# A change to a kernel

A Trainium2 kernel in Tile. Each change is traced through the code before it is run; then its result is given, and at the end why.

## The inputs

From the reference program:

~~~python
kernel_name = 'mk_audio_tower_d1_tok_aud1d512_400009'
~~~

The reference program's inputs, by name, type and shape:

~~~text
x: float32 [32, 160000]
L0_attn_W_Q: float32 [8, 512, 64]
L0_attn_W_K: float32 [8, 512, 64]
L0_attn_W_V: float32 [8, 512, 64]
L0_attn_W_G: float32 [512, 512]
L0_attn_W_O: float32 [512, 512]
L0_attn_gn_weight: float32 [512]
L0_attn_gn_bias: float32 [512]
L0_ffn_W: float32 [256, 512]
L0_ffn_B_param: float32 [256, 512]
L0_ffn_attn_cos: float32 [256, 512]
L0_ffn_attn_sin: float32 [256, 512]
L0_ffn_proj_cos_w: float32 [512, 256]
L0_ffn_proj_sin_w: float32 [512, 256]
~~~

## The kernel

This version passes the check below. Parts that the changes do not touch are left out, as marked.

~~~python
import heapq
import math
from contextlib import ExitStack
import numpy as np
import concourse.bass as bass
import concourse.tile as tile
from concourse import mybir
from concourse._compat import with_exitstack
from concourse.masks import make_identity
F32 = mybir.dt.float32
I32 = mybir.dt.int32
I16 = mybir.dt.int16
AF = mybir.ActivationFunctionType
ALU = mybir.AluOpType
AX = mybir.AxisListType
PSUM = bass.MemoryType.PSUM
DRAM = bass.MemoryType.DRAM
P = 128
HOP = 512
H, DH = 8, 64
NF = 256
LUT = 4096
NC4 = HOP // P
EPS = 1e-5
SHARE = dict(rows=5.0, copy=2.5, norm=11.0, turn=0.7, rotary=4.2, scores=6.4, exps=1.5, head=3.5,
             pair=0.8, gate=3.5, silu=0.8, group=7.0, affine=5.0)
TIMES = dict(rows=3, copy=5, norm=2, turn=4, rotary=4, scores=4, exps=1, head=8, pair=4, gate=1,
             silu=1, group=1, affine=1)
WHOLE = sum(SHARE[k] * TIMES[k] for k in SHARE)
RING = 8
UNITS = 32
SLOT = 24
HALF = SLOT // 2
STARTS = (0, 2, 4, *range(6, 35))
AFF = -985.0
SLACK, PATIENT, QUICK = 800.0, 18000, (2, 32)
FROM, TO, LEAD, NARROW = -900.0, -899.0, 8.0, 2
NT = 3
TWO_PI32 = float(np.float32(2.0 * np.pi))
ANG = TWO_PI32 / LUT
PI32 = TWO_PI32 / 2.0
TO_IDX = float(np.float32(LUT / (2.0 * np.pi)))
RSQRT_SEED = 0x5F3759DF
DMA_NS = 500.0
class Plan:
    WAIT = 300.0
    LAND = 2500.0
    OWN = 0.8
    def __init__(self):
        self.ops = []
        self.other = {}
        self.wait = []
        self.slack = self.WAIT
    def add(self, key, eng, dur, fn, r=(), w=(), other=None):
        if other:
            self.other[len(self.ops)] = other
        self.wait.append(self.slack)
        self.ops.append((key, eng, dur, fn, tuple(r), tuple(w)))
    def named(self, name):
        return {x for o in self.ops for x in (*o[4], *o[5]) if x[0] == name}
# ... lines 61 to 77 left out
    def emit(self):
        ops = self.ops
        after = [[] for _ in ops]
# ... lines 81 to 110 left out
        while left:
# ... lines 112 to 137 left out
            for j in after[i]:
                same = ops[j][1] == e and e != "SP"
                at[j] = max(at[j], end + (0.0 if same else self.wait[i]))
                count[j] -= 1
                if count[j] == 0:
# ... lines 143 to 145 left out
def tile_audio_tower(ctx: ExitStack, tc: tile.TileContext, t: dict, out: bass.AP):
    nc = tc.nc
    n_seq, S = t["frames"].shape[0], t["frames"].shape[3]
    STEP = (S - 1) // NT
    N = S - STEP * (NT - 1)
    assert STEP + 1 == N <= P
    ROW0 = [i * STEP for i in range(NT)]
    N_X, N_IX, N_TRIG, N_HOT, N_PA = 2, 5, 5, 4, 4
    const = ctx.enter_context(tc.tile_pool(name="const", bufs=1))
    psum = ctx.enter_context(tc.tile_pool(name="psum", bufs=1, space=PSUM))
    dram = ctx.enter_context(tc.tile_pool(name="dram", bufs=1, space=DRAM))
    ident = const.tile([P, P], F32, name="ident")
    make_identity(nc, ident)
    xT_d = dram.tile([P, NC4, n_seq * S], F32, name="xT_d")
    sums_d = dram.tile([NF // UNITS, 2, n_seq, UNITS, S], F32, name="sums_d")
    f_d = dram.tile([NF // UNITS, P, 2, NC4, UNITS], F32, name="f_d")
    wv_d = dram.tile([NC4, P, HOP], F32, name="wv_d")
    h_d = dram.tile([n_seq, S, HOP], F32, name="h_d")
    class Buffers:
        def __init__(self, name, pool, psum, n_rows=2):
# ... lines 166 to 170 left out
            def sb(key, *shape):
                return pool.tile([P, *shape], F32, name=f"{name}_{key}")
# ... lines 173 to 182 left out
            self.xnT = sb("xnT", NC4, S)
# ... lines 184 to 201 left out
            self.st = sb("st", NT, nc.vector.BN_STATS_DIM)
# ... lines 203 to 207 left out
        def k(self, key, *i):
            return (self.name, key, *i)
        def banks(self, *i):
            return [self.k("W", x) for x in i]
        def every(self, key, n):
            return [self.k(key, x) for x in range(n)]
        def load(self, plan, key, src, r=()):
            i = self.n_ring % self.n_rows
            self.n_ring += 1
            plan.add(key, "SP", DMA_NS, lambda: nc.sync.dma_start(self.ring[i], src), r,
                     (self.k("ring", i),))
            return i
    def copy(plan, key, eng, n, dst, src, r, w):
        if eng == "ACT":
            plan.add(key, eng, 220 + 0.833 * n, lambda: nc.scalar.copy(dst, src), r, w)
        else:
            plan.add(key, eng, 160 + 1.042 * n, lambda: nc.vector.tensor_copy(dst, src), r, w,
                     (220 + 0.833 * n, lambda: nc.scalar.copy(dst, src)))
    def rsqrt(plan, key, val, r, u, kv, kr, ku, early):
        def seed():
            nc.vector.tensor_scalar(
                u.bitcast(I32), val.bitcast(I32), 1, None, ALU.logical_shift_right
            )
            nc.vector.tensor_scalar(
                r.bitcast(I32), u.bitcast(I32), -1.0, float(RSQRT_SEED), ALU.mult, ALU.add
            )
        def newton():
            for _ in range(3):
                nc.vector.scalar_tensor_tensor(u, r, -0.5, r, ALU.mult, ALU.mult)
                nc.vector.tensor_tensor(u, u, val, ALU.mult)
                nc.vector.scalar_tensor_tensor(r, u, 1.5, r, ALU.add, ALU.mult)
        def patient():
            for _ in range(3):
                nc.gpsimd.tensor_tensor(u, r, r, ALU.mult)
                nc.gpsimd.tensor_tensor(u, u, val, ALU.mult)
                nc.gpsimd.tensor_scalar(u, u, -0.5, 1.5, ALU.mult, ALU.add)
                nc.gpsimd.tensor_tensor(r, r, u, ALU.mult)
# ... lines 245 to 251 left out
            def stats(i=i):
                nc.vector.bn_stats(x.st[:N, i, :], x.h[:N, i, :])
                nc.vector.bn_aggr(x.mv[:N, i, :], x.st[:N, i, :])
# ... lines 255 to 271 left out
    def transposed(plan, key, x):
        for c in range(NC4):
            def go(c=c):
                for i in range(NT):
                    nc.tensor.transpose(
                        x.W[:, c, ROW0[i] : ROW0[i] + N], x.h[:N, i, c * P : (c + 1) * P],
                        ident[:N, :N],
                    )
            plan.add(key, "PE", 400, go, x.rows_of, x.banks(c))
    def rows(plan, key, x, lhsT, src, r, order=range(NT), src_r=(), banks=(0, 1, 2)):
        for c in range(NC4):
            k = x.load(plan, key, src[c], src_r)
            for to, i in zip(banks, order):
                plan.add(
                    key, "PE", 970,
                    lambda c=c, i=i, k=k, to=to: nc.tensor.matmul(
                        x.W[:N, to, :], lhsT[:, c, ROW0[i] : ROW0[i] + N], x.ring[k],
                        start=(c == 0), stop=(c == NC4 - 1)
                    ),
                    (*r, x.k("ring", k)), x.banks(to),
                )
    def columns(plan, key, x, bank, src, y=None):
        y = y or x
        k = x.load(plan, key, src)
        w = x.ring[k].rearrange("p (c n) -> p c n", n=P)
        for c in range(NC4):
            plan.add(
                key, "PE", 600,
                lambda c=c: nc.tensor.matmul(y.W[:, bank, :S], w[:, c, :], x.xnT[:, c, :],
                                             start=(c == 0), stop=(c == NC4 - 1)),
                (x.k("xnT"), x.k("ring", k)), y.banks(bank),
            )
    def attention(plan, keys, sq, x, eng, swap_m=None, early=False, quick=False):
        done = [0.0]
        plan.slack = plan.WAIT if early else SLACK
        def step(stage=None):
            if stage:
                done[0] += SHARE[stage]
            return keys(done[0] / WHOLE)
        def residual(key, load):
            for i in range(NT):
                f0 = 1 if i and not load else 0
                d, s = h_d[sq, ROW0[i] + f0 : ROW0[i] + N, :], x.h[f0:N, i, :]
                if load:
                    plan.add(key, "SP", DMA_NS, lambda d=d, s=s: nc.sync.dma_start(s, d),
                             (("h_d", sq),), x.rows_of)
                else:
                    plan.add(key, "SP", DMA_NS, lambda d=d, s=s: nc.sync.dma_start(d, s),
                             x.rows_of, (("h_d", sq),))
        hs, probs, room, us = x.rows_of, x.probs, x.room, x.every("u", 2)
# ... lines 322 to 366 left out
                def go(i=i, b=b, y=y):
                    for a in range(2):
                        nc.tensor.matmul(
                            y.W[:N, b + a, :S], qk[a * DH : a * DH + DH, 0, ROW0[i] : ROW0[i] + N],
                            qk[a * DH : a * DH + DH, 1, :], start=True, stop=True)
# ... lines 372 to 386 left out
        key = step("exps")
        for a0 in (0, H // 2):
            def exps(a0=a0):
                if eng == "DVE":
                    nc.scalar.activation(x.prob[:N, a0 : a0 + H // 2], x.prob[:N, a0 : a0 + H // 2],
                                         AF.Exp)
                for a in range(a0, a0 + H // 2):
                    for i in range(NT if eng == "ACT" else 0):
                        nc.scalar.activation(x.prob[:N, a, i, :], x.prob[:N, a, i, :], AF.Exp,
                                             accum_out=x.sm[:N, i, a : a + 1])
                if a0:
                    nc.scalar.activation(x.lu[:1, 0:1], x.lu[:1, 0:1], AF.Silu)
# ... lines 399 to 408 left out
        for hd in range(H):
            key = step("head")
            a, d = hd, hd % 2
            y, y3 = x.sets[-1 - hd % len(x.sets)], x.sets[hd // 2 % len(x.sets)]
            plan.add(key, "SP", DMA_NS,
                     lambda hd=hd, d=d: nc.sync.dma_start(x.dec[d], t["decay"][hd]),
                     (), (us[d],))
            for jj in range(NT):
                j = NT - 1 - jj
                def go(a=a, jj=jj, j=j, y=y):
                    for i in range(NT):
                        nc.tensor.transpose(
                            y.W[:N, jj, ROW0[i] : ROW0[i] + N],
                            x.prob[:N, a, i, ROW0[j] : ROW0[j] + N], ident[:N, :N],
                        )
                plan.add(key, "PE", 400, go, (probs[a],), y.banks(jj))
            def decayed(a=a, d=d, y=y):
                window = x.dec[d][:N].rearrange("p (a s) -> p a s", a=1)
                w3 = bass.AP(
                    tensor=window.tensor, offset=window.offset,
                    ap=[list(window.ap[0]), [STEP, NT], [1, S]],
                )
                nc.vector.tensor_tensor(x.prob[:N, a], y.W[:N, :NT, :S], w3, ALU.mult)
            plan.add(key, "DVE", 1150, decayed, (us[d], *y.banks(0, 1, 2)),
                     (probs[a],))
            if hd % 2 == 0:
                continue
            for jj in range(NT):
                def go(g=hd // 2, jj=jj, y3=y3):
                    for b in range(2):
                        nc.tensor.matmul(
                            y3.W[b * DH : (b + 1) * DH, 3, :S],
                            x.v[:N, jj, g, b * DH : (b + 1) * DH],
                            x.prob[:N, 2 * g + b, jj, :], start=(jj == 0), stop=(jj == NT - 1))
                plan.add(key, "PE", 650, go, (*probs[hd - 1 : hd + 1], hs[hd // 2]), y3.banks(3))
            plan.add(step("pair"), "DVE", 550,
                     lambda g=hd // 2, y3=y3: nc.vector.tensor_copy(x.yT[:, g, :], y3.W[:, 3, :S]),
                     y3.banks(3), (hs[hd // 2],),
                     (450, lambda g=hd // 2, y3=y3: nc.scalar.copy(x.yT[:, g, :], y3.W[:, 3, :S])))
        key = step("gate")
# ... lines 449 to 451 left out
        plan.add(step("silu"), "ACT", 1270,
                 lambda y=y: nc.scalar.activation(x.u, y.W[:, :, :S], AF.Silu),
                 y.banks(0, 1, 2, 3), us)
        key = step("group")
        def tables():
            nc.sync.dma_start(x.of_head, t["of_head"])
            nc.sync.dma_start(x.head_w, t["head_w"])
        plan.add(key, "SP", 2 * DMA_NS, tables, (), (room[2],))
        if eng == "ACT":
            plan.add(key, "ACT", 1300,
                     lambda: nc.scalar.activation(x.sqT, x.yT, AF.Square), hs, room[:2])
        else:
            plan.add(key, "DVE", 1460,
                     lambda: nc.vector.tensor_tensor(x.sqT, x.yT, x.yT, ALU.mult), hs, room[:2],
                     (1240, lambda: nc.scalar.activation(x.sqT, x.yT, AF.Square)))
        for i in range(NT):
            def sums(i=i):
                for c in range(NC4):
                    nc.tensor.matmul(x.W[:N, 0, i * H : (i + 1) * H],
                                     x.sqT[:, c, ROW0[i] : ROW0[i] + N], x.of_head[:, c, :],
                                     start=(c == 0), stop=(c == NC4 - 1))
            plan.add(key, "PE", 820, sums, room, x.banks(0))
        def variance():
            f = lambda tl: tl[:N].rearrange("p i h -> p (i h)")
            nc.vector.scalar_tensor_tensor(f(x.gv), f(x.sm), EPS, f(x.sm), ALU.mult, ALU.mult)
            nc.vector.scalar_tensor_tensor(
                f(x.gv), x.W[:N, 0, : NT * H], 1.0 / DH, f(x.gv), ALU.mult, ALU.add)
# ... lines 479 to 481 left out
        def factors():
            for i in range(NT):
                nc.tensor.transpose(x.W[:H, 1, ROW0[i] : ROW0[i] + N], x.gr[:N, i, :], ident[:N, :N])
        plan.add(step("turn"), "PE", 400, factors, (x.k("gr"),), x.banks(1))
        plan.add(step(), "DVE", 500,
                 lambda: nc.vector.tensor_copy(x.rT, x.W[:H, 1, :S]), x.banks(1), (room[1],))
        key = step("turn")
        for c in range(NC4):
            plan.add(key, "PE", 610,
                     lambda c=c: nc.tensor.matmul(x.W[:, c, :S], x.head_w[:, c, :], x.rT,
                                                  start=True, stop=True),
                     room[1:], x.banks(c))
        key = step("affine")
        plan.add(key, "DVE", 1460,
                 lambda: nc.vector.tensor_tensor(x.sqT, x.yT, x.W[:, :, :S], ALU.mult),
                 (*hs, *x.banks(0, 1, 2, 3)), room[:2])
        residual(step(), True)
        for c in range(NC4):
            plan.add(key, "DVE", 530,
                     lambda c=c: nc.vector.scalar_tensor_tensor(
                         x.u[:, c, :], x.sqT[:, c, :], gnb[:, c : c + 1], x.u[:, c, :],
                         ALU.add, ALU.mult),
                     room[:2], us)
        rows(plan, step("rows"), x, x.u, t["wo"], us)
        plan.add(step("copy"), "DVE", 1760,
                 lambda: nc.vector.tensor_tensor(x.h[:N], x.h[:N], W3, ALU.add),
                 x.banks(0, 1, 2), hs)
        residual(step(), False)
        layernorm(plan, step("norm"), x, early or quick)
        transposed(plan, step("turn"), x)
        key = step("copy")
        copy(plan, key, eng, NC4 * S, x.u, x.W[:, :, :S], x.banks(0, 1, 2, 3), us)
        plan.add(key, "SP", DMA_NS,
                 lambda: nc.sync.dma_start(xT_d[:, :, sq * S : (sq + 1) * S], x.u),
                 us, (("xT_d", sq),))
    def output(plan, key, sq, x, second=False):
        plan.slack = SLACK
        room, hs, sums, us = x.room, x.rows_of, x.u, x.every("u", 2)
        hres, h, order = x.hres, x.h, (0, 1, 2)
        if second:
            wide = x.wide[:, 3 * NT * S : 3 * NT * S + 2 * NT * HOP]
            hres, h = (wide[:, i * NT * HOP : (i + 1) * NT * HOP].rearrange("p (i d) -> p i d", d=HOP)
                       for i in range(2))
            sums, us, room, hs, order = x.xnT, [x.k("xnT")], x.probs[3:5], x.probs[4:7], (3, 0, 1)
        plan.add(key, "SP", 1, lambda: None, (), us)
        for b in range(NF // UNITS):
            m, r0 = b * UNITS // P, b * UNITS % P
            plan.add(key, "SP", DMA_NS,
                     lambda m=m, r0=r0, b=b: nc.sync.dma_start(
                         sums[r0 : r0 + UNITS, 2 * m : 2 * m + 2, :],
                         sums_d[b, :, sq].rearrange("k n s -> n k s")),
                     (("sums_d", sq, b), *us), (x.k("sums", sq, b),))
        for i in range(NT):
            plan.add(
                key, "SP", DMA_NS,
                lambda i=i: nc.sync.dma_start(
                    hres[:N, i, :], h_d[sq, ROW0[i] : ROW0[i] + N, :]),
                (("h_d", sq),), room,
            )
        rows(plan, key, x, sums, t["proj"],
             (*us, *(x.k("sums", sq, b) for b in range(NF // UNITS))), banks=order)
        for j, n in ((0, 3),) if not second else ((0, 1), (1, 2)):
            plan.add(key, "ACT", 220 + 427 * n,
                     lambda j=j, n=n: nc.scalar.activation(
                         h[:N, j : j + n], x.W[:N, order[j] : order[j] + n, :], AF.Silu),
                     x.banks(*order[j : j + n]), hs)
        plan.add(key, "DVE", 1760,
                 lambda: nc.vector.tensor_tensor(h[:N], h[:N], hres[:N], ALU.add),
                 room, hs)
        for i in range(NT):
            f0 = 1 if i else 0
            plan.add(
                key, "SP", DMA_NS,
                lambda i=i, f0=f0: nc.sync.dma_start(
                    out[sq, ROW0[i] + f0 : ROW0[i] + N, :], h[f0:N, i, :]),
                hs, (("out", sq, i),),
            )
    pools = {}
    now = {}
    used = {}
    def new(name, i, shape, dt=F32, bufs=1, pool="work"):
        now[name, i] = pools[pool].tile(shape, dt, tag=name, name=name, bufs=bufs)
        return now[name, i]
    def place(name, bufs):
        used[name] = used.get(name, -1) + 1
        return used[name] % bufs
    def every(i):
        return [("ix", i, z) for z in range(SLOT)]
    def ffn_round(plan, k0, blk, ring):
        plan.slack = plan.WAIT
        r, sq0 = len(ring), ring[0]
        n_banks = -(-r // 4)
        inside = [min(4, r - 4 * bk) for bk in range(n_banks)]
        spread = {1: 4, 2: 2, 3: 1, 4: 1}
        full = SLOT if r > 1 else 4 * N_HOT
        sizes = [full, 8, 4, 4] if not k0 else [full]
        slots, room = [[]], sizes[-1]
        for c in range(NC4):
            for n in range(UNITS):
                b0 = 0
                while b0 < r:
                    if not room:
                        slots.append([])
                        sizes = sizes[: max(1, len(sizes) - 1)]
                        room = sizes[-1]
                    nb = min(room, r - b0)
                    slots[-1].append((n, c, b0, nb, sizes[-1] - room))
                    b0 += nb
                    room -= nb
        banks, hot, xs, fs = {}, {}, {}, {}
        key = k0
        for parts in slots:
            first, last = parts is slots[0], parts is slots[-1]
            L = sum(o[3] for o in parts)
            E = L * S
            for c in dict.fromkeys(o[1] for o in parts):
                if c not in xs:
                    y, fz = xs[c], fs[c] = place("xT", N_X), place("f", N_X)
                    plan.add(key - 10, "SP", DMA_NS,
                             lambda c=c, fz=fz: nc.sync.dma_start(
                                 new("f", fz, [P, 2, UNITS], bufs=N_X), f_d[blk, :, :, c, :]),
                             ("f_d",), (("f", fz),))
                    if k0 or c > 1:
                        plan.add(key - 10, "SP", DMA_NS,
                                 lambda c=c, y=y: nc.sync.dma_start(
                                     xT[:, y, : r * S], xT_d[:, c, sq0 * S : (sq0 + r) * S]),
                                 [("xT_d", sq) for sq in ring], (("xT", y),))
            for n, c in dict.fromkeys((o[0] // 4 * 4, o[1]) for o in parts):
                if (n, c) not in hot:
                    z = hot[n, c] = place("hot", N_HOT)
                    plan.add(key - 4, "SP", DMA_NS,
                             lambda n=n, c=c, z=z: nc.sync.dma_start(
                                 new("hot", z, [P, 4, 2, 32], bufs=N_HOT),
                                 t["hot"][:, c, blk * UNITS + n : blk * UNITS + n + 4]),
                             (), (("hot", z),))
            x = [place("ix", N_IX) for _ in range(2)]
            for n, c, b0, nb, at in parts:
                def index(x=x, n=n, b0=b0, nb=nb, at=at, y=xs[c], fz=fs[c]):
                    f = now["f", fz]
                    nc.vector.tensor_scalar(
                        ix[:, x[0], at * S : (at + nb) * S],
                        xT[:, y, b0 * S : (b0 + nb) * S],
                        f[:, 0, n : n + 1], f[:, 1, n : n + 1], ALU.mult, ALU.add)
                def index_act(x=x, n=n, b0=b0, nb=nb, at=at, y=xs[c], fz=fs[c]):
                    f = now["f", fz]
                    nc.scalar.activation(
                        ix[:, x[0], at * S : (at + nb) * S],
                        xT[:, y, b0 * S : (b0 + nb) * S], AF.Identity,
                        bias=f[:, 1, n : n + 1], scale=f[:, 0, n : n + 1])
# ... lines 631 to 633 left out
            def quarter(x=x, E=E):
                nc.vector.tensor_scalar(
                    ix[:, x[1], :E], ix[:, x[0], :E], float(LUT // 4), None, ALU.add)
            plan.add(key, "DVE", 170 + 0.26 * E, quarter, every(x[0]), every(x[1]))
            def mask(x=x, E=E):
                for i in ([slice(x[0], x[1] + 1)] if x[0] < x[1] else [slice(i, i + 1) for i in x]):
                    nc.vector.tensor_scalar(ix[:, i, :E], ix[:, i, :E], LUT - 1, LUT // 2,
                                            ALU.bitwise_and, ALU.bitwise_xor)
            plan.add(key, "DVE", 170 + 0.26 * 2 * E, mask, (), [*every(x[0]), *every(x[1])])
            for k in (1, 0):
                w = sorted(place("trig", N_TRIG) for _ in range(2))
                run = L // len(w)
                assert run * len(w) == L
                def sines(k=k, x=x, w=w, run=run, L=L):
                    if len(w) > 1:
                        o = trig[:, w[0] : w[1] + 1 : w[1] - w[0], : run * S]
                        i = ix[:, x[1 - k], : L * S].rearrange("p (h e) -> p h e", h=2)
                    else:
                        o, i = trig[:, w[0], : L * S], ix[:, x[1 - k], : L * S]
                    nc.scalar.activation(o, i, AF.Sin, bias=-PI32, scale=ANG)
                plan.add(key, "ACT", 115 + 0.8333 * E, sines, every(x[1 - k]),
                         [("trig", h) for h in w])
                if first:
                    banks[k] = [place("pa", N_PA) for _ in range(n_banks)]
                for h, z in enumerate(w):
                    mine = [(n, c, b, at + b - b0 - h * run) for n, c, b0, nb, at in parts
                            for b in range(b0, b0 + nb) if 0 <= at + b - b0 - h * run < run]
                    def go(k=k, z=z, mine=mine, first=first and h == 0):
                        step = 4 if 1 in inside else 2
                        for some in dict.fromkeys((n // step, c) for n, c, *_ in mine):
                            for bk, p in enumerate(banks[k]):
                                q = inside[bk]
                                wide = spread[q]
                                for n, c, b, at in mine:
                                    if (n // step, c) != some or b // 4 != bk:
                                        continue
                                    g = b - 4 * bk + q * (n % wide)
                                    nc.tensor.matmul(
                                        sums_W[:, p, :][g * 32 : g * 32 + 32, :S],
                                        now["hot", hot[n // 4 * 4, c]][:, n % 4, k, :],
                                        trig[:, z, at * S : (at + 1) * S],
                                        start=(n < wide and c == 0),
                                        stop=(n >= UNITS - wide and c == NC4 - 1),
                                    )
                    plan.add(key - 1, "PE", 156 * run, go,
                             (("trig", z), *(("hot", hot[o[0] // 4 * 4, o[1]]) for o in mine)),
                             [("pa", p) for p in banks[k]])
                key += L / SLOT
                if not last:
                    continue
                for bk, p in enumerate(banks[k]):
                    q, sq = inside[bk], sq0 + 4 * bk
                    plan.add(key, "DVE", 490,
                             lambda p=p, rows=32 * q * spread[q]: nc.vector.tensor_copy(
                                 new("part", 0, [P, S])[:rows], sums_W[:rows, p, :S]),
                             (("pa", p),), ("part",),
                             (450, lambda p=p, rows=32 * q * spread[q]: nc.scalar.copy(
                                 new("part", 0, [P, S])[:rows], sums_W[:rows, p, :S])))
                    def store(k=k, q=q, sq=sq):
                        part, wide = now["part", 0], spread[q]
                        if wide == 1:
                            nc.sync.dma_start(
                                sums_d[blk, k, sq : sq + q].rearrange("q n s -> (q n) s"),
                                part[: q * 32])
                            return
                        for g in range(4):
                            b, u = g % q, g // q
                            nc.sync.dma_start(sums_d[blk, k, sq + b, u::wide],
                                              part[g * 32 + u : g * 32 + 32 : wide, :])
                    plan.add(key, "SP", DMA_NS * (4 if spread[q] > 1 else 1), store, ("part",),
                             [("sums_d", sq + b, blk) for b in range(q)])
    def load(key, *shape):
        tl = const.tile([P, *shape], F32, name=key)
        nc.sync.dma_start(tl, t[key])
        return tl
    gnb = load("gnb", NC4)
    def affine(plan, key, x):
        both = x.wide[:, : 2 * NC4 * NF]
        whole = x.wide[:, 2 * NC4 * NF : 3 * NC4 * NF].bitcast(I32)
        fs, fb = both[:, : NC4 * NF], both[:, NC4 * NF :]
        wf = x.xnT.rearrange("p c s -> p (c s)")[:, : NC4 * NF]
        probs = x.probs[:4]
        def fetch():
            for tl, key in ((fs, "fw"), (fb, "fb")):
                nc.sync.dma_start(tl.rearrange("p (c n) -> p c n", n=NF), t[key])
        plan.add(key, "SP", 2 * DMA_NS, fetch, (), probs)
        plan.add(key, "ACT", 1100, lambda: nc.scalar.activation(fs, fs, AF.Abs), (), probs)
        for z in range(NC4):
            cols = slice(z * NF, (z + 1) * NF)
            b, i, w = fb[:, cols], whole[:, cols], wf[:, cols]
            k = x.k("fb", z)
            for dur, go in (
                    (230, lambda b=b: nc.vector.tensor_scalar(b, b, TO_IDX, None, ALU.mult)),
                    (230, lambda b=b, i=i: nc.vector.tensor_copy(i, b)),
                    (230, lambda i=i, w=w: nc.vector.tensor_copy(w, i)),
                    (370, lambda b=b, w=w: nc.vector.tensor_tensor(b, b, w, ALU.subtract)),
                    (230, lambda i=i: nc.vector.tensor_scalar(i, i, LUT - 1, None, ALU.bitwise_and)),
                    (230, lambda i=i, w=w: nc.vector.tensor_copy(w, i)),
                    (370, lambda b=b, w=w: nc.vector.tensor_tensor(b, b, w, ALU.add))):
                plan.add(key, "DVE", dur, go, probs, (k,))
        for z in range(2 * NC4):
            a, k = fs[:, z * P : (z + 1) * P], x.k("fs", z)
            for dur, go in (
                    (170, lambda a=a: nc.vector.tensor_scalar(a, a, 1.0, None, ALU.add)),
                    (900, lambda a=a: nc.vector.reciprocal(a, a)),
                    (170, lambda a=a: nc.vector.tensor_scalar(a, a, TO_IDX, None, ALU.mult))):
                plan.add(key, "DVE", dur, go, probs, (k,))
        def store():
            b4 = both.rearrange("p (k c n) -> p k c n", k=2, n=NF)
            for blk in range(NF // UNITS):
                nc.sync.dma_start(f_d[blk], b4[:, :, :, blk * UNITS : (blk + 1) * UNITS])
        plan.add(key, "SP", NF // UNITS * DMA_NS, store,
                 [*(x.k("fb", z) for z in range(NC4)), *(x.k("fs", z) for z in range(2 * NC4))],
                 ("f_d", x.k("xnT"), *probs))
    plan = Plan()
    PS = psum.tile([P, 8, 512], F32, name="PS")
    A, sums_W = Buffers("a", const, PS[:, :4]), PS[:, 4:]
    pools["work"] = ctx.enter_context(tc.tile_pool(name="work", bufs=1))
    ix = pools["work"].tile([P, N_IX, SLOT * S], I16, name="ix")
    trig = pools["work"].tile([P, N_TRIG, HALF * S], F32, name="trig")
    xT = pools["work"].tile([P, N_X, RING * S], F32, name="xT")
    def opening(plan):
# ... lines 756 to 761 left out
        def key(*name):
            dead.append(("o", *name))
            return dead[-1]
        def room(n):
            for z in spaces:
                if z[2] - z[1] >= n:
                    z[1] += n
                    return z[0][:, z[1] - n : z[1]]
            assert False, n
        def sb(*shape):
            tl = room(int(np.prod(shape)))
            if len(shape) == 1:
                return tl
            names = "abc"[: len(shape)]
            return tl.rearrange(f"p ({' '.join(names)}) -> p {' '.join(names)}",
                                **dict(zip(names, shape)))
        prio = [0.0]
        def at(k):
            prio[0] = -1000.0 + k
        def op(eng, dur, fn, r=(), w=()):
            plan.add(prio[0], eng, dur, fn, r, w)
        def fetch(dst, src, w):
            op("SP", DMA_NS, lambda: nc.sync.dma_start(dst, src), (), w)
        kw = [*(A.k("W", z) for z in range(4)), *(key("W", z) for z in range(4))]
        first = room(NC4 * S + NC4 * HOP)
        frames = first[:, : NC4 * S].rearrange("p (c s) -> p c s", s=S)
        dct = first[:, NC4 * S :].rearrange("p (c d) -> p c d", d=HOP)
# ... lines 789 to 793 left out
        h, hn, v = sb(NT, HOP), sb(NT, HOP), sb(NT, HOP)
        xnT, table, turn = sb(NC4, S), sb(4, S), sb(4, S)
        raw = [sb(S) for _ in range(2)]
        qk = [sb(2, S) for _ in range(NC4)]
# ... lines 798 to 805 left out
        gv, gr, gu = ([sb(NT, H // 2) for _ in range(2)] for _ in range(3))
        st, mv = sb(NT, nc.vector.BN_STATS_DIM), sb(NT, 2)
        lv, lr, lu = sb(NT), sb(NT), sb(NT)
        spare = trig[:, 4, : NC4 * S].rearrange("p (c s) -> p c s", s=S)
# ... lines 810 to 826 left out
        def root(val, r, u, k_val, k_r, k_u):
            rsqrt(plan, prio[0], val, r, u, k_val, k_r, k_u, True)
        at(0)
        for c in range(NC4):
            fetch(frames[:, c], t["frames"][0][:, c], (kf[c],))
            fetch(dct[:, c], t["dct"][c], (kd[c],))
        def swaps():
            for i in range(2):
                nc.vector.tensor_copy(swap_m[:, i::2], ident[:, 1 - i :: 2])
# ... lines 836 to 839 left out
                op("PE", 1050, lambda c=c, i=i: nc.tensor.matmul(
                    PS[:N, 4 + i, :], frames[:, c, ROW0[i] : ROW0[i] + N], dct[:, c],
                    start=(c == 0), stop=(c == NC4 - 1)), (kf[c], kd[c]), (kw[4 + i],))
        def norm(src, k_src):
            root_in = [k_mv[i] for i in range(NT)]
            op("DVE", 200, lambda: nc.vector.tensor_scalar(
                lv[:N], mv[:N, :, 1], 1.0, EPS, ALU.mult, ALU.add), root_in, (k_lv,))
            root(lv[:N], lr[:N], lu[:N], k_lv, k_lr, k_lu)
            for i in range(NT):
                op("DVE", 550, lambda i=i: nc.vector.tensor_scalar(
                    hn[:N, i, :], src(i), mv[:N, i, 0:1], lr[:N, i : i + 1],
                    ALU.subtract, ALU.mult), (k_mv[i], k_lr, k_src[i]), (khn[i],))
        def stats(i, src, k):
            def go():
                nc.vector.bn_stats(st[:N, i, :], src)
                nc.vector.bn_aggr(mv[:N, i, :], st[:N, i, :])
            op("DVE", 850, go, (k,), (k_mv[i],))
# ... lines 857 to 860 left out
        def turned(W, kW):
            for i in range(NT):
                for c in range(NC4):
                    op("PE", 135, lambda i=i, c=c: nc.tensor.transpose(
                        W[:, c, ROW0[i] : ROW0[i] + N], hn[:N, i, c * P : (c + 1) * P],
                        ident[:N, :N]), (khn[i],), (kW[c],))
# ... lines 867 to 869 left out
                op("DVE", 480, lambda c=c: nc.vector.tensor_copy(xnT[:, c], PS[:, c, :S]),
                   (kw[c],), (kx[c],))
# ... lines 872 to 895 left out
        op("DVE", 2300, lambda: nc.vector.tensor_reduce(means, w3, AX.X, ALU.add), wvs, (key("means"),))
        op("DVE", 180, lambda: nc.vector.tensor_scalar(means, means, 1.0 / DH, None, ALU.mult),
           (), (("o", "means"),))
        op("DVE", 2300, lambda: nc.vector.tensor_tensor(
            w3, w3, means.unsqueeze(2).to_broadcast((P, NC4 * H, DH)), ALU.subtract),
           (("o", "means"),), wvs)
# ... lines 902 to 907 left out
                op("PE", 930, lambda c=c, i=i, jj=jj: nc.tensor.matmul(
                    PS[:N, 4 + jj, :], xnT[:, c, ROW0[i] : ROW0[i] + N], wv[:, c],
                    start=(c == 0), stop=(c == NC4 - 1)), (kx[c], *wvs), (kw[4 + jj],))
# ... lines 911 to 913 left out
        for g in range(NC4):
            at(10 + g)
            for b, w, k_w in ((0, wq[g], kwq[g]), (1, wk[g], kwk[g])):
                w, z = w.rearrange("p (c n) -> p c n", n=P), 2 * b
                for c in range(NC4):
                    op("PE", 450, lambda w=w, c=c, z=z: nc.tensor.matmul(
                        PS[:, z, :S], w[:, c, :], xnT[:, c], start=(c == 0), stop=(c == NC4 - 1)),
                       (kx[c], k_w), (kw[z],))
                rw, k_rw = raw[b], k_raw[b]
                op("ACT", 430, lambda rw=rw, z=z: nc.scalar.copy(rw, PS[:, z, :S]), (kw[z],), (k_rw,))
                op("PE", 600, lambda rw=rw, z=z: nc.tensor.matmul(
                    PS[:, z + 1, :S], swap_m, rw, start=True, stop=True), (k_rw, k_swap), (kw[z + 1],))
                tn = turn[:, 2 * b : 2 * b + 2]
                op("DVE", 830, lambda b=b, tn=tn, z=z: nc.vector.tensor_tensor(
                    tn, PS[:, z : z + 2, :S], table[:, b::2], ALU.mult),
                   (k_table, *kw[z : z + 2]), (k_turn[b],))
                op("DVE", 480, lambda g=g, b=b, tn=tn: nc.vector.tensor_tensor(
                    qk[g][:, b], tn[:, 0], tn[:, 1], ALU.add), (k_turn[b],), (kqk[g][b],))
            for i in range(NT):
                z = 4 + (g * NT + i) % 2 * 2
                m, km = mx[(g * NT + i) % 4], k_mx[(g * NT + i) % 4]
                def score(g=g, i=i, z=z):
                    for a in range(2):
                        nc.tensor.matmul(
                            PS[:N, z + a, :S], qk[g][a * DH : a * DH + DH, 0, ROW0[i] : ROW0[i] + N],
                            qk[g][a * DH : a * DH + DH, 1, :], start=True, stop=True)
                op("PE", 690, score, kqk[g], kw[z : z + 2])
                op("DVE", 830, lambda m=m, z=z: nc.vector.tensor_reduce(
                    m[:N], PS[:N, z : z + 2, :S], AX.X, ALU.max, negate=True), kw[z : z + 2], (km,))
                def exps(g=g, i=i, z=z, m=m):
                    for a in range(2):
                        nc.scalar.activation(prob[:N, 2 * g + a, i, :], PS[:N, z + a, :S], AF.Exp,
                                             bias=m[:N, a : a + 1], scale=1.0,
                                             accum_out=sm[:N, i, 2 * g + a : 2 * g + a + 1])
# ... lines 948 to 950 left out
        for c in range(NC4):
            fetch(wo[c], t["wo"][c], (kwo[c],))
        for g in range(NC4):
            at(14 + g / 8)
            w = wg[g].rearrange("p (c n) -> p c n", n=P)
            for c in range(NC4):
                op("PE", 450, lambda g=g, w=w, c=c: nc.tensor.matmul(
                    PS[:, 3, :S], w[:, c, :], xnT[:, c], start=(c == 0), stop=(c == NC4 - 1)),
                   (kx[c], kwg[g]), (kw[3],))
            op("ACT", 430, lambda g=g: nc.scalar.copy(gate[:, g], PS[:, 3, :S]), (kw[3],), (kg[g],))
        at(15)
        op("ACT", 2650, lambda: nc.scalar.activation(gate, gate, AF.Silu),
           [("o", "sm", NC4 - 1, i) for i in range(NT)], kg)
        for g in range(NC4):
            at(20 + g)
            for hd in (2 * g, 2 * g + 1):
                for jj in range(NT):
                    z = (4, 5, 7)[jj]
                    def pieces(hd=hd, jj=jj, z=z):
                        for i in range(NT):
                            nc.tensor.transpose(
                                PS[:N, z, ROW0[i] : ROW0[i] + N],
                                prob[:N, hd, i, ROW0[NT - 1 - jj] : ROW0[NT - 1 - jj] + N], ident[:N, :N])
                    op("PE", 320, pieces, [("o", "e", hd, i) for i in range(NT)], (kw[z],))
                    op("DVE", 480, lambda hd=hd, jj=jj, z=z: nc.vector.tensor_tensor(
                        pd[hd % 4][:N, jj], PS[:N, z, :S], dec[hd][:N, jj * STEP : jj * STEP + S], ALU.mult),
                       (k_dec[hd], kw[z]), (k_pd[hd % 4][jj],))
            def product(g=g):
                for jj in range(NT):
                    for b in range(2):
                        nc.tensor.matmul(
                            PS[b * DH : (b + 1) * DH, 6, :S],
                            v[:N, jj, g * P + b * DH : g * P + (b + 1) * DH],
                            pd[(2 * g + b) % 4][:N, jj, :], start=(jj == 0), stop=(jj == NT - 1))
            op("PE", 1800, product, (*k_pd[2 * g % 4], *k_pd[2 * g % 4 + 1], *kv), kw[6:7])
            op("ACT", 430, lambda g=g: nc.scalar.activation(sqT[:, g], PS[:, 6, :S], AF.Square),
               kw[6:7], (ks[g], k_table))
            op("DVE", 480, lambda g=g: nc.vector.tensor_copy(yT[:, g], PS[:, 6, :S]), kw[6:7], (ky[g], *k_turn))
            if g % 2 == 0:
                continue
            half, hd = g // 2, slice(g // 2 * H // 2, (g // 2 + 1) * H // 2)
            z = 3 if g == 1 else 7
            at(22.7 if g == 1 else 23.5)
            for i in range(NT):
                for c in (g - 1, g):
                    op("PE", 110, lambda c=c, i=i, g=g, hd=hd, z=z: nc.tensor.matmul(
                        PS[:N, z, i * H // 2 : (i + 1) * H // 2], sqT[:, c, ROW0[i] : ROW0[i] + N],
                        of_head[:, c, hd], start=(c == g - 1), stop=(c == g)), (ks[c], k_oh), (kw[z],))
            s3, u, r, w = sm[:N, :, hd], gv[half][:N], gr[half][:N], gu[half][:N]
            k_u, k_r, k_w = k_gv[half], k_gr[half], k_gu[half]
            op("DVE", 180, lambda u=u, s3=s3: nc.vector.scalar_tensor_tensor(
                u, s3, EPS, s3, ALU.mult, ALU.mult),
               [("o", "sm", c, i) for c in (g - 1, g) for i in range(NT)], (k_u,))
            op("DVE", 200, lambda u=u, z=z: nc.vector.scalar_tensor_tensor(
                u, PS[:N, z, : NT * H // 2].rearrange("p (i h) -> p i h", i=NT), 1.0 / DH, u,
                ALU.mult, ALU.add), (kw[z],), (k_u,))
            root(u, r, w, k_u, k_r, k_w)
            for i in range(NT):
                op("PE", 140, lambda i=i, r=r, z=z: nc.tensor.transpose(
                    PS[: H // 2, z, ROW0[i] : ROW0[i] + N], r[:, i, :], ident[:N, :N]), (k_r,), (kw[z],))
            op("DVE", 480, lambda half=half, z=z: nc.vector.tensor_copy(
                rT[half][: H // 2], PS[: H // 2, z, :S]), (kw[z],), (k_rT[half],))
            for c in (g - 1, g):
                op("PE", 600, lambda c=c, z=z, half=half: nc.tensor.matmul(
                    PS[:, z, :S], head_w[half][: H // 2, c, :], rT[half][: H // 2], start=True, stop=True),
                   (k_rT[half], k_hw), (kw[z],))
                op("DVE", 480, lambda c=c, z=z: nc.vector.tensor_tensor(
                    sqT[:, c], yT[:, c], PS[:, z, :S], ALU.mult), (kw[z], ky[c]), (ks[c],))
                op("DVE", 530, lambda c=c: nc.vector.scalar_tensor_tensor(
                    gate[:, c], sqT[:, c], gnb[:, c : c + 1], gate[:, c], ALU.add, ALU.mult),
                   (ks[c],), (kg[c],))
        at(23.8)
        for c in range(NC4):
            for i in range(NT):
                op("PE", 930, lambda c=c, i=i: nc.tensor.matmul(
                    PS[:N, 4 + i, :], gate[:, c, ROW0[i] : ROW0[i] + N], wo[c],
                    start=(c == 0), stop=(c == NC4 - 1)), (kg[c], kwo[c]), (kw[4 + i],))
        at(24)
        for i in range(NT):
            op("DVE", 650, lambda i=i: nc.vector.tensor_tensor(
                h[:N, i], h[:N, i], PS[:N, 4 + i, :], ALU.add), (kw[4 + i],), (kh[i],))
            stats(i, h[:N, i], kh[i])
        norm(lambda i: h[:N, i], kh)
        turned(sums_W, kw[4:])
        for c in range(NC4):
            op("ACT" if c % 2 == 0 else "DVE", 430 if c % 2 == 0 else 480,
               lambda c=c: (nc.vector.tensor_copy if c % 2 else nc.scalar.copy)(xts[c], PS[:, 4 + c, :S]),
               (kw[4 + c],), (k_xts[c], ("o", "xts", c)))
        for c in range(NC4):
            op("SP", DMA_NS, lambda c=c: nc.sync.dma_start(xT_d[:, c, :S], xts[c]),
               (k_xts[c], ("o", "xts", c)), (("xT_d", 0),) if not c else (("xT_d", 0, c),))
        for i in range(NT):
            f0 = 1 if i else 0
            op("SP", DMA_NS, lambda i=i, f0=f0: nc.sync.dma_start(
                h_d[0, ROW0[i] + f0 : ROW0[i] + N, :], h[f0:N, i]), (kh[i],), (("h_d", 0),))
        stands = [*(("pa", z) for z in range(N_PA)), *(("trig", z) for z in range(N_TRIG) if z != 4),
                  *(z for i in range(N_IX) for z in every(i))]
        plan.add(-999.0, "POOL", 1, lambda: None, (), [*dead, *stands])
    affine(plan, AFF, A)
    opening(plan)
    attention(plan, lambda x: FROM + (TO - FROM) * x, 1, A, "ACT", None, True)
    life = NF // UNITS
    n_rounds = STARTS[-1] + life
    rings, key_of = [], [0.0]
    for rd in range(n_rounds):
        rings.append([q for q, st in enumerate(STARTS) if st <= rd < st + life])
        key_of.append(key_of[-1] + 2.0 * UNITS * NC4 * len(rings[-1]) / SLOT)
    times, p, k = [], 2, max(TO, 0.0)
    while p < n_seq:
        due = [(key_of[STARTS[q]] - LEAD - k) / (q - p + 1) for q in range(p, n_seq)]
        for _ in range(int(np.argmin(due)) + 1):
            times.append(k)
            k += min(due)
            p += 1
    times.append(k)
    events = []
    for rd in range(n_rounds):
        events.append((key_of[rd], 3, lambda rd=rd: ffn_round(plan, key_of[rd], rd % life, rings[rd])))
    shift = [0.0] * len(times)
    for q, st in enumerate(STARTS):
        b = int(q > 0 and STARTS[q - 1] == st)
        k = key_of[st + life] + 3 + b
        after = [i for i, y in enumerate(times[:-1]) if y >= k]
        if after:
            k = times[after[0]] + shift[after[0]]
            shift[after[0]] += 7.5
        events.append((k, 0, lambda k=k, q=q, second=b == 1 and not after: output(
            plan, k, q, A, second)))
    for i in range(len(times) - 1):
        k, e = times[i] + shift[i], times[i + 1]
        narrow = len(rings[int(np.searchsorted(key_of, k, "right")) - 1]) <= NARROW
        events.append((k, 1, lambda k=k, e=e, i=i, narrow=narrow: attention(
            plan, lambda x: k + (e - k) * x, 2 + i, A, "ACT" if narrow else "DVE",
            quick=QUICK[0] <= i + 2 < QUICK[1])))
    for _, _, go in sorted(events, key=lambda y: y[:2]):
        go()
    with tc.manual_schedule():
        plan.emit()
def _constants(S):
    f = np.float32
    k = np.arange(HOP)[:, None].astype(np.float64)
    tt = np.arange(HOP)[None, :].astype(np.float64)
    d = np.cos(np.pi * (2.0 * tt + 1.0) * k / (2.0 * HOP))
    scale = np.full((HOP, 1), np.sqrt(2.0 / HOP))
    scale[0, 0] = np.sqrt(1.0 / HOP)
    dct = (scale * d).astype(f)
    c = {"dct": _rows(dct.T)}
    half = DH // 2
    sv = ((np.arange(0, DH, 2, dtype=f) + f(0.4 * DH)) / f(1.4 * DH)).astype(f)
    power = (np.arange(S, dtype=f) / f(512)).astype(f)
    zeta = np.power(sv[None, :].astype(np.float64), power[:, None]).astype(f)
    freq = (np.arange(half, dtype=f) / f(half)).astype(np.float64)
    inv_freq = (f(1.0) / np.power(10000.0, freq).astype(f)).astype(f)
    ang = (np.arange(S, dtype=f)[:, None] * inv_freq[None, :]).astype(np.float64)
    sin, cos = np.sin(ang).astype(f), np.cos(ang).astype(f)
    both = []
    for val in (cos, sin):
        for z in (zeta, (f(1.0) / zeta).astype(f)):
            both.append(np.tile(np.repeat(val * z, 2, axis=-1).T, (2, 1)))
    for b in both[2:]:
        b[0::2] *= f(-1.0)
    c["turn_qk"] = np.ascontiguousarray(np.stack(both, 1))
    lo, hi = f(math.log(1.0 / 32)), f(math.log(1.0 / 512))
    step = np.arange(H, dtype=f) / f(H - 1)
    lin = (lo * (f(1.0) - step) + hi * step).astype(f)
    lin[-1] = hi
    gam = (f(1.0) - np.exp(lin.astype(np.float64)).astype(f)).astype(f)
    off = (S - 1) // NT * (NT - 1)
    dist = np.abs(np.arange(P)[:, None] + off - np.arange(off + S)[None, :])
    dec = np.power(gam.astype(np.float64)[:, None, None], dist[None].astype(np.float64))
    c["decay"] = dec.astype(f)
    d = np.arange(HOP)
# ... lines 1123 to 1125 left out
def _features(w):
    return np.ascontiguousarray(w.reshape(-1, P, w.shape[-1]).transpose(1, 0, 2))
def _rows(w):
    return np.ascontiguousarray(w.reshape(-1, P, w.shape[-1]))
def _columns(w):
    return np.ascontiguousarray(
        w.reshape(NC4, P, NC4, P).transpose(2, 1, 0, 3)
    ).reshape(NC4, P, HOP)
def _layout(x, W_Q, W_K, W_V, W_G, W_O, gn_weight, gn_bias, W, B_param, attn_cos, attn_sin, pc, psn):
    nb, length = x.shape
    pad = HOP - length % HOP
    S = (length + pad) // HOP
    fr = np.pad(x, ((0, 0), (0, pad))).reshape(nb, S, NC4, P)
    a = {"frames": np.ascontiguousarray(fr.transpose(0, 3, 2, 1))}
    def heads(w):
        return w.transpose(1, 0, 2).reshape(HOP, H * DH)
# ... lines 1142 to 1149 left out
    a["fw"], a["fb"] = _features(W.T), _features(B_param.T)
    n = np.arange(NF)
    att = np.stack([_features(attn_cos.T), _features(attn_sin.T)], 2)
    hot = np.zeros((P, NC4, NF, 2, 32), np.float32)
    hot[:, :, n, :, n % 32] = att.transpose(3, 0, 1, 2)
    a["hot"] = hot
    pr = np.stack([pc.T.reshape(-1, P, HOP), psn.T.reshape(-1, P, HOP)], 1)
    a["proj"] = np.ascontiguousarray(pr.reshape(-1, P, HOP))
    a.update(_constants(S))
    return a, S
_ARGS = [
# ... lines 1161 to 1164 left out
def kernel(**inputs):
    import concourse.bacc as bacc
    from concourse.bass_utils import run_bass_kernel_spmd
    arrays, S = _layout(*(np.asarray(inputs[k]) for k in _ARGS))
    nb = np.asarray(inputs["x"]).shape[0]
    nc = bacc.Bacc("TRN2", target_bir_lowering=False, num_devices=1,
                   dynamic_dma_scratch_size=1024)
    aps = {
        k: nc.dram_tensor(f"in_{k}", a.shape, mybir.dt.from_np(a.dtype), kind="ExternalInput").ap()
        for k, a in arrays.items()
    }
    out = nc.dram_tensor("out", (nb, S, HOP), F32, kind="ExternalOutput").ap()
# ... lines 1177 to 1181 left out
~~~

## The check

Each version is built for the chip and then run in the instruction-level simulator with its race detector on. The run must end, and the outputs must be finite and agree with the reference within bounds. A version can fail by a data race, a semaphore race, a deadlock, NaN or inf, wrong values, a read of memory that it has not written, or a refusal by the build. The simulator fills memory that was never written with NaN and refuses most reads of bytes that still belong to an earlier tile. Tile gives a tile its slot at its first write; tiles of one tag take their slots in the order in which the code first writes them, while other ready work may be reordered; a deadlock over slots is found when the kernel is built.

## Change 1, to the kernel above

~~~diff
--- before.py
+++ after.py
@@ -556,6 +556,63 @@
                     out[sq, ROW0[i] + f0 : ROW0[i] + N, :], h[f0:N, i, :]),
                 hs, (("out", sq, i),),
             )
+    def closing(plan, key, sq, x):
+        plan.slack = SLACK
+        us, last = x.every("u", 2), NF // UNITS - 1
+        rows_of = [P, P, P - UNITS, P - UNITS]
+        ends = x.wide[:, NT * HOP : (NT + 2) * HOP].rearrange("p (k d) -> p k d", d=HOP)
+        def fetch():
+            for g in range(P // UNITS):
+                for k in range(2):
+                    nc.sync.dma_start(ends[g * UNITS : (g + 1) * UNITS, k, :],
+                                      t["proj"][2 + k][P - UNITS :])
+        ours = x.k("closing")
+        plan.add(key, "SP", 1, lambda: None, (), (*us, *x.room, *x.rows_of, ours))
+        plan.add(key, "SP", 2 * P // UNITS * DMA_NS, fetch, (ours,), (x.k("ends"),))
+        for b in range(last):
+            m, r0 = b * UNITS // P, b * UNITS % P
+            plan.add(key, "SP", DMA_NS,
+                     lambda m=m, r0=r0, b=b: nc.sync.dma_start(
+                         x.u[r0 : r0 + UNITS, 2 * m : 2 * m + 2, :],
+                         sums_d[b, :, sq].rearrange("k n s -> n k s")),
+                     (("sums_d", sq, b), ours), (x.k("sums", sq, b),))
+        for i in range(NT):
+            plan.add(
+                key, "SP", DMA_NS,
+                lambda i=i: nc.sync.dma_start(
+                    x.hres[:N, i, :], h_d[sq, ROW0[i] : ROW0[i] + N, :]),
+                (("h_d", sq), ours), (x.k("res", i),))
+        for c in range(NC4):
+            j = x.load(plan, key, t["proj"][c])
+            some = range(4) if c < 2 else range(4, last)
+            for i in range(NT):
+                plan.add(
+                    key, "PE", 1050,
+                    lambda c=c, i=i, j=j: nc.tensor.matmul(
+                        x.W[:N, i, :], x.u[: rows_of[c], c, ROW0[i] : ROW0[i] + N],
+                        x.ring[j][: rows_of[c]], start=(c == 0), stop=False),
+                    (ours, *(x.k("sums", sq, b) for b in some), x.k("ring", j)), x.banks(i))
+        for k in (1, 0):
+            for i in range(NT):
+                plan.add(
+                    key, "PE", 1050,
+                    lambda k=k, i=i: nc.tensor.matmul(
+                        x.W[:N, i, :], x.xnT[:, k, ROW0[i] : ROW0[i] + N], ends[:, k, :],
+                        start=False, stop=(k == 0)),
+                    (x.k("ends"), ("last", k)), x.banks(i))
+        for i in range(NT):
+            f0 = 1 if i else 0
+            plan.add(key, "ACT", 650,
+                     lambda i=i: nc.scalar.activation(x.h[:N, i], x.W[:N, i, :], AF.Silu),
+                     (ours, *x.banks(i)), (x.k("end", i),))
+            plan.add(key, "DVE", 650,
+                     lambda i=i: nc.vector.tensor_tensor(
+                         x.h[:N, i], x.h[:N, i], x.hres[:N, i], ALU.add),
+                     (x.k("res", i),), (x.k("end", i),))
+            plan.add(key, "SP", DMA_NS,
+                     lambda i=i, f0=f0: nc.sync.dma_start(
+                         out[sq, ROW0[i] + f0 : ROW0[i] + N, :], x.h[f0:N, i, :]),
+                     (x.k("end", i),), (("out", sq, i),))
     pools = {}
     now = {}
     used = {}
@@ -567,14 +624,14 @@
         return used[name] % bufs
     def every(i):
         return [("ix", i, z) for z in range(SLOT)]
-    def ffn_round(plan, k0, blk, ring):
+    def ffn_round(plan, k0, blk, ring, final):
         plan.slack = plan.WAIT
         r, sq0 = len(ring), ring[0]
         n_banks = -(-r // 4)
         inside = [min(4, r - 4 * bk) for bk in range(n_banks)]
         spread = {1: 4, 2: 2, 3: 1, 4: 1}
         full = SLOT if r > 1 else 4 * N_HOT
-        sizes = [full, 8, 4, 4] if not k0 else [full]
+        sizes = [full, 8, 4, 4] if not k0 else [4, 4, 8, *[full] * 7] if final else [full]
         slots, room = [[]], sizes[-1]
         for c in range(NC4):
             for n in range(UNITS):
@@ -683,6 +740,12 @@
                     continue
                 for bk, p in enumerate(banks[k]):
                     q, sq = inside[bk], sq0 + 4 * bk
+                    if final:
+                        plan.add(key, "DVE", 490,
+                                 lambda k=k, p=p: nc.vector.tensor_copy(A.xnT[:, k, :], sums_W[:, p, :S]),
+                                 (("pa", p), *(() if k else (A.k("xnT"),))),
+                                 (("last", k), *((A.k("xnT"),) if k else ())))
+                        continue
                     plan.add(key, "DVE", 490,
                              lambda p=p, rows=32 * q * spread[q]: nc.vector.tensor_copy(
                                  new("part", 0, [P, S])[:rows], sums_W[:rows, p, :S]),
@@ -1065,9 +1128,15 @@
     times.append(k)
     events = []
     for rd in range(n_rounds):
-        events.append((key_of[rd], 3, lambda rd=rd: ffn_round(plan, key_of[rd], rd % life, rings[rd])))
+        events.append((key_of[rd], 3, lambda rd=rd: ffn_round(
+        plan, key_of[rd], rd % life, rings[rd], rd == n_rounds - 1)))
     shift = [0.0] * len(times)
+    assert len(rings[-1]) == 1
     for q, st in enumerate(STARTS):
+        if q == n_seq - 1:
+            events.append((key_of[st + life - 1] + 4, 0, lambda k=key_of[st + life - 1] + 4: closing(
+                plan, k, n_seq - 1, A)))
+            continue
         b = int(q > 0 and STARTS[q - 1] == st)
         k = key_of[st + life] + 3 + b
         after = [i for i, y in enumerate(times[:-1]) if y >= k]
~~~

### Trace

1. The hunks in order.
   - New `closing`: SP loads into `x.wide` (as `ends`), `x.u`, `x.hres` and the ring; PE writes PSUM banks 0 to 2 of `x.W`; ACT and DVE work on `x.h`; stores go to `out`.
   - `ffn_round` gains `final`.
   - Slot sizes for the final round become `[4, 4, 8, *[full] * 7]`.
   - In the final round, `part` and its store to `sums_d` give way to a copy from `sums_W` into `A.xnT[:, k, :]`, with keys `("last", k)`.
   - The event loop passes `rd == n_rounds - 1`, asserts one ring member, and replaces `output` by `closing` for the last sequence.

2. Slot sizes. With r = 1, `full = 4 * N_HOT` = 16. Room starts at `sizes[-1]` = 16, and every refill drops one entry. The slots hold 7 × 16 = 112, then 8, 4 and 4, making 128 = NC4 × UNITS. Each L is even, so `run * len(w) == L` holds (8, 4, 2, 2). The last slot is the fourth of four entries, and `last` is met once. The 16-entry slots touch four hot groups, which N_HOT = 4 covers. No fault lies here.

3. Final sums layout. q = 1 and `wide = spread[1]` = 4, so g = n % 4. Feature n lands in partitions g*32 + n of bank p, and the other rows of each one-hot group are zeros. The `start` flag is set for n < 4 at c = 0, one in each 32-row quadrant, so all 128 partitions are written. `closing` repeats 32 rows of `proj` four times in `ends`; contracting over 128 partitions then sums the four groups. The reduction scheme is sound. The copy is a fp32 PSUM read on VectorE into SBUF, which is legal, and the shape [P, S] matches `sb("xnT", NC4, S)`.

4. Keys on xnT. The loop is `for k in (1, 0)`. The k = 1 copy writes `("last", 1)` and `xnT`. The k = 0 copy reads `xnT` and writes `("last", 0)`. The closing matmuls read `("last", k)`. Events are sorted by key; the final round is at `key_of[41]` and closing at `key_of[41] + 4`, so the writes are planned before the reads. This is ordered as far as the printed keys show; the body of `emit` is partly left out.

5. Memory for `ends`. It takes `x.wide` columns 1536 to 2559. Closing writes `x.room` first through the marker, and the fetch reads `ours`. Whether `room` covers those columns rests on `__init__`, partly left out. `output` with `second` places its buffers from 3*NT*S on and lists `probs[3:5]`, which suggests that a head takes NT*S columns and that these columns fall in the first three heads. No printed line contradicts this.

6. PSUM for `closing`. The group in bank i starts at c = 0 with `start=True`, runs c = 1 to 3, then k = 1 and k = 0 with `stop=(k == 0)`. Each bank holds one group, and [N, 512] fp32 is one bank. K is 128 for c < 2 and 96 for c = 2, 3, both operands starting at partition 0. Legal.

7. Which block does the final round compute? `closing` takes `last = NF // UNITS - 1` = 7. It loads `for b in range(last)`, blocks 0 to 6, from `sums_d`, and `t["proj"][2 + k][P - UNITS :]`, the rows of features 224 to 255, for the final sums. The round call is `rd % life` with `rd == n_rounds - 1`. `STARTS = (0, 2, 4, *range(6, 35))` has 3 + 29 = 32 entries and ends at 34. `life` = 256 // 32 = 8 and `n_rounds` = 42. So rd = 41, and blk = 41 % 8 = 1, not 7.

8. Rounds of the last sequence, q = 31, st = 34: rd 34 to 41 give blk 2, 3, 4, 5, 6, 7, 0, 1. Rounds 34 to 40 store blocks 2, 3, 4, 5, 6, 7 and 0 through `store` into `sums_d[blk, k, sq]`. Round 41, blk = 1, has `final` true and takes `continue` before both the `part` copy and the store.

9. Who, then, writes `sums_d[1, :, 31]`? The only writer of `sums_d` is `store` in `ffn_round`. An earlier round with blk = 1 is rd = 33, whose ring is the q with st <= 33 < st + 8; q = 31 has st = 34 and is absent. Rounds 1, 9, 17 and 25 exclude it too. Stores cover only `sq : sq + q` or `sq + b` of their own ring. So block 1 of sequence 31 is never written.

10. Who reads it? `closing` with b = 1 has m = 0 and r0 = 32: `x.u[32:64, 0:2, :]` from `sums_d[1, :, 31]`. The key `("sums_d", 31, 1)` has no writer, so it waits on nothing. The DRAM tile comes from the pool `dram` and is filled by nothing else. The bytes are thus unwritten, NaN in the simulator, on every schedule.

11. The rest of the same mismatch: block 7, stored in round 39, is never loaded. The final sums of block 1 in `xnT` meet the `proj` rows of block 7. Even with finite bytes the last sequence would be wrong. Nothing checks the block: `assert len(rings[-1]) == 1` looks at ring length only.

12. Residual and output tail. `hres` loads read `("h_d", 31)` and write `("res", i)`; the ADD reads it. The Silu writes `("end", i)`, then ADD, then the store. Overlapping rows use `f0`, as in `output`. No fault.

13. Weighing. The read of `sums_d[1, :, 31]` is certain and comes in the DMA loads, before the matmul could carry NaN into PSUM and before the wrong pairing could show. The forecast is a read of memory never written. NaN in the output is the nearest alternative, should the DRAM read be let through.

Verdict before the run: it reads memory that it has not written, or goes out of bounds (chance of passing: 3 in 100).

### Result

The version produced NaN or inf.

~~~text
NonfiniteError: sums_d_69 has 20032 nan elements, 100%
~~~

## Trying a fix

Steps 7 to 11 found this fault: the 20032 elements of `sums_d_69`, all NaN, fit one [2, UNITS, S] slab with S = 313, that of block 1 and sequence 31. The repair here makes the final round compute block 7, which `closing` assumes throughout; renumbering the rounds suffices.

~~~diff
--- before.py
+++ after.py
@@ -1130,5 +1130,5 @@
     for rd in range(n_rounds):
         events.append((key_of[rd], 3, lambda rd=rd: ffn_round(
-        plan, key_of[rd], rd % life, rings[rd], rd == n_rounds - 1)))
+        plan, key_of[rd], (rd - n_rounds) % life, rings[rd], rd == n_rounds - 1)))
     shift = [0.0] * len(times)
     assert len(rings[-1]) == 1
~~~

Round 41 now gets -1 % 8 = 7, and rounds 34 to 40 store blocks 0 to 6 of sequence 31, exactly what `closing` loads. Every other sequence still meets eight consecutive rounds, hence all eight blocks. Round 0 starts at block 6, which `affine` stores with the rest under `f_d`. The remaining risk is a second fault hidden in `closing`, such as the place of `ends` or an order that rests on left-out lines; it looks small. Chance of passing: 87 in 100.

The patched version passed the check.

The run confirms that the renumbering cures the fault: the final round now computes the block that `closing` leaves out, and the check passes; the patched version was not run on a chip. It adds no order and gives up no part of the change. The agreement stays implicit: `closing` still fixes block 7, and the assert still tests the ring's length only. The pass does not show where `ends` lies in the left-out `__init__`.

## Why change 1 failed

The check's rule decides: the simulator fills unwritten memory with NaN. Before the change every round ended in `store`, and `output` loaded all eight blocks, so any block could come last. A round whose sums stay on chip must compute the block that its consumer leaves out.

A chip would be harmed too (not run). By the code, block 1's sums meet block 7's weights and stale DRAM enters sequence 31.

The trace in hindsight. The cause was right, but the kind of failure ranked first was not the one reported. Step 13 forecasts "a read of memory never written" and keeps "NaN in the output" as the alternative. The checker reported the same unwritten read as nonfinite data in `sums_d`, not in `out`. Steps 7 to 10 decided it.

Step 2 is false in "the fourth of four entries": the sizes make 7 + 3 = 10 slots, and the last is the tenth, holding four entries. The total of 128 stands.

Step 11's second fault, block 7 never loaded and its weights paired with block 1, has the same root, and the patched version removes it with the first. Step 5 rested on the partly unprinted `__init__`, step 4 on `emit`; the patched version passes with both left as they were, which agrees with these steps without proving the left-out lines.

To carry over. When a change keeps the last round's result on chip instead of storing it, compute that round's block from the schedule (here `rd % life`), and check that the consumer skips exactly this block and pairs it with its own weights.
